# A change to a kernel

A Trainium2 kernel in raw Bass. Each change is traced through the code before it is run; then its result is given, and at the end why.

## The inputs

From the reference program:

~~~python
kernel_name = 'mk_audio_tower_d1_tok_audfeat256_r4_620835'
~~~

The reference program's inputs, by name, type and shape:

~~~text
x: float32 [128, 64, 750]
L0_tok_w: float32 [1, 64]
L0_tok_b: float32 [1]
L0_attn_Q: float32 [8, 32, 64]
L0_attn_K: float32 [8, 32, 64]
L0_attn_VO: float32 [8, 64, 64]
L0_ffn_hl_w: float32 [4, 16, 64]
L0_ffn_hl_b: float32 [4, 16]
L0_ffn_wq: float32 [4, 4, 16, 16]
L0_ffn_wk: float32 [4, 16, 16]
L0_ffn_wv: float32 [4, 16, 16]
L0_ffn_gate_w: float32 [4, 4, 64]
L0_ffn_gate_b: float32 [4, 4]
L0_ffn_ln_g: float32 [16]
L0_ffn_ln_b: float32 [16]
L0_ffn_fc1_w: float32 [16, 16]
L0_ffn_fc1_b: float32 [16]
L0_ffn_fc2_w: float32 [16, 16]
L0_ffn_fc2_b: float32 [16]
L0_ffn_fnorm_g: float32 [16]
L0_ffn_fnorm_b: float32 [16]
L0_ffn_fgate_w: float32 [4, 64]
~~~

## The kernel

This version passes the check below. Parts that the changes do not touch are left out, as marked.

~~~python
from contextlib import ExitStack
import concourse.bass as bass
from concourse import mybir
F32 = mybir.dt.float32
BF16 = mybir.dt.bfloat16
ALU = mybir.AluOpType
ACT = mybir.ActivationFunctionType
AX = mybir.AxisListType
NBATCH, NFEAT, NTIME = 128, 64, 750
KW = 8
NTOK = -(-NTIME // KW)
TP = 96
HEADS, RANK = 8, 32
NH, NE, HD = 4, 4, 16
QB = 32
WIDTH = [QB, 2 * QB, NTOK]
START = [0, QB, 3 * QB]
SROW = START[2] + NTOK
# ... lines 19 to 21 left out
def positive(v):
    return not isinstance(v, int) or v > 0
def exists(m, total):
    return not isinstance(m, int) or 0 <= m < total
# ... lines 26 to 30 left out
def audio_tower(nc, x, tok_w, tok_b, attn_q, attn_k, attn_vo, hl_w, hl_b, wq, wk, wv, gate_w, gate_b,
                ln_g, ln_b, fc1_w, fc1_b, fc2_w, fc2_b, fnorm_g, fnorm_b, fgate_w, out):
    with ExitStack() as ctx:
        def sb(name, shape, dt=F32):
            return ctx.enter_context(nc.sbuf_tensor(name, shape, dt))
        def sem(name):
            return ctx.enter_context(nc.semaphore(name))
        psum = ctx.enter_context(nc.psum_tensor("psum", [128, 8, 512], F32))
        ident_w = sb("ident_w", [128, 128])
        ident = ident_w[:, :]
# ... lines 41 to 45 left out
        vo_w = sb("vo_w", [128, HEADS // 2, NFEAT])
# ... lines 47 to 86 left out
        def tok_S(G):
            return psum[:, G % 2, 0:128]
        def tok_P():
            return psum[:, 2, 0:TP]
        def x_bank(f):
            return psum[:, 3 + f, :]
        def x_out(Q):
            return psum[0:TP, 6 + Q % 2, 0:4 * NFEAT]
        V2 = 8
        V4 = 4
        NQUAD = NBATCH // 4
        HP = HEADS // 2
        NT = 3
# ... lines 100 to 106 left out
        xn = sb("xn", [TP, V4, 4, 2, NFEAT])
        xT = sb("xT", [128, 2, 4, TP])
        kp = sb("kp", [128, 2, 4, HP, TP])
        mx = sb("mx", [128, NT, 2, HP])
        pl = sb("pl", [128, NT, 2, HP])
        pr = sb("pr", [128, NT, 2, HP])
        pu = sb("pu", [128, NT, 2, HP, NTOK])
        pT = sb("pT", [NTOK, 2, 2, HP, NT, 4, TB])
        cT = sb("cT", [128, 4, HP, TP])
# ... lines 116 to 124 left out
        at_q = sem("at_q")
        at_scored = sem("at_scored")
        at_maxed = sem("at_maxed")
        at_shifted = sem("at_shifted")
        at_exped = sem("at_exped")
        at_summed = sem("at_summed")
        at_inverted = sem("at_inverted")
        at_normed = sem("at_normed")
        at_pturned = sem("at_pturned")
        at_pT = sem("at_pT")
        at_mixed = sem("at_mixed")
        at_cT = sem("at_cT")
        at_out = sem("at_out")
        at_added = sem("at_added")
        g_made = sem("g_made")
        g_ready = sem("g_ready")
        at_Q = psum[:, 0, 0:4 * TP].rearrange("p (b t) -> p b t", b=4)
        def at_proj(half):
            return psum[:, 7 * half, 0:4 * TP].rearrange("p (b t) -> p b t", b=4)
        def at_bank(slot, par):
            return psum[:, 1 + 2 * slot + par, 0:HP * NTOK]
        def at_S(slot):
            return psum[:, 1 + 2 * slot:3 + 2 * slot, 0:HP * NTOK].rearrange("p a (h u) -> p a h u", h=HP)
        def at_P(ring):
# ... lines 149 to 156 stand in the diff
        wk_s = sb("wk_s", [HD, NH, HD])
        wvT = sb("wvT", [HD, NH, HD])
        m_s = sb("m_s", [HD, NH, NE, HD])
        aq = sb("aq", [NFEAT + 1, NE, NH, 32])
        wsx = sb("wsx", [NFEAT + 1, NH, 32])
        wtok = sb("wtok", [NFEAT + 1, 2, NH, HD])
        gT = sb("gT", [128, 2, NH * NE])
        gbb = sb("gbb", [TP, NH * NE])
        gam = sb("gam", [TP, 2, HD])
        bet = sb("bet", [TP, 2, HD])
        fc1 = sb("fc1", [NFEAT, 128])
        b1 = sb("b1", [NFEAT, 1])
        fc2 = sb("fc2", [NFEAT + 1, NFEAT])
        fgT = sb("fgT", [NFEAT, NH])
        causA = sb("causA", [QB, NE * QB], BF16)
        causB = sb("causB", [QB, NH, QB], BF16)
        l3_bn = sb("l3_bn", [TP, 4, 6])
        l3_mv = sb("l3_mv", [TP, 4, 2])
        l3_ve = sb("l3_ve", [TP, 4])
        l3_rs = sb("l3_rs", [TP, 4])
        x3T = sb("x3T", [NFEAT + 1, 4, TP])
        va = sb("va", [TP, 2, 4, NH, 32])
# ... lines 179 to 197 left out
        sxd = sb("sxd", [128, 2, 4, NH, NTOK])
# ... lines 199 to 201 left out
        pu3 = sb("pu3", [128, 2, NH, NJ, NTOK])
# ... lines 203 to 211 left out
        pT3 = sb("pT3", [NTOK, NH, NE, NJ, QB])
# ... lines 213 to 221 left out
        S = {n: sem(n) for n in names3.split()}
# ... lines 223 to 229 left out
        F_ = psum[:, 0, :]
        def front_bank(g, e):
            return psum[:, (e + 1) % 4 if isinstance(g, int) and g == 0 else 0, 0:4 * TP]
        SJ = [psum[:, 2, NH * WIDTH[1]:NH * (WIDTH[1] + WIDTH[0])].rearrange("p (n u) -> p n u", n=NH),
              psum[:, 2, 0:NH * WIDTH[1]].rearrange("p (n u) -> p n u", n=NH),
              psum[:, 1, 0:NH * WIDTH[2]].rearrange("p (n u) -> p n u", n=NH)]
        CT = psum[:, 5, 0:NE * TP]
        C3 = psum[0:TP, 5, :].rearrange("p (e n c) -> p e n c", n=NH, c=32)
        R0, R1 = psum[:, 6, :], psum[:, 7, :]
        def P3(n):
            return psum[0:NTOK, 3 + n % 2, 0:NJ * 128]
# ... lines 241 to 243 left out
        def _(sp):
            def load(G):
                for p in range(GP):
                    slot = GP * (G % 2) + p
                    if positive(GQ * (G - 2) + p // 2 + 1):
# ... lines 249 to 254 left out
            for par in range(2):
                sp.dma_start(vo_w[64 * par:64 * par + 64, :, :],
                               attn_vo.rearrange("(hp par) d e -> par d hp e", par=2)[par]).then_inc(attn_loaded, 16)
# ... lines 258 to 260 left out
            for n in range(NH):
# ... lines 262 to 266 left out
                slow(b1[rows, :], fc1_b.rearrange("(i o) -> i o", o=1))
# ... lines 268 to 281 left out
            def store(g, g2, quad):
                sp.wait_ge(ho_made, g + 1)
                sp.dma_start(quad.rearrange("b t f -> t b f"),
                             ho[0:NTOK, g2, :].rearrange("t (b f) -> t b f", b=4)).then_inc(out_done[g2], 16)
# ... lines 286 to 291 left out
        def _(pool):
# ... lines 293 to 301 left out
            pool.affine_select(out=ident, in_=ident, compare_op=ALU.not_equal, fill=1.0,
                               base=0, pattern=[[-1, 128]], channel_multiplier=1).then_inc(pool_own, 1)
            for par in range(2):
                pool.memset(pick[:, par, 16 * par:16 * par + 16], 1.0).then_inc(picked, 1)
            pool.wait_ge(picked, 2)
            for par in range(2):
                k = pick[:, par, 16 * par:16 * par + 16]
# ... lines 309 to 311 left out
            for par in range(2):
                k = pick[:, par, 16 * par:16 * par + 16]
                pool.affine_select(out=k, in_=k, compare_op=ALU.is_ge, fill=0.0, base=KW - 1,
                                   pattern=[[KW, 16]], channel_multiplier=-1).then_inc(picked, 1)
            def ln_power(g):
                pool.wait_ge(ln_var, g + 1)
                if positive(g):
                    pool.wait_ge(ln_done, g)
                pool.tensor_tensor(ln_rs[:, 0:4], ln_ve[:, 0:4], neg_half[:, 0:4], ALU.pow).then_inc(ln_rstd, 1)
            def ln_apply(g, r):
                pool.wait_ge(ln_agg, g + 1)
                pool.tensor_tensor(xc[:, :, :], h[:, bass.ds(4 * g, 4), :], bcast(ln_mv[:, :, 0], 2, NFEAT),
                                   ALU.subtract).then_inc(ln_cent, 1)
                pool.wait_ge(ln_cent, g + 1)
                pool.wait_ge(ln_rstd, g + 1)
                if positive(4 * (g - V4)):
                    pool.wait_ge(at_mixed, 4 * (g - V4) + 4)
                elif not isinstance(g, int) or g == V4:
                    pool.wait_ge(at_mixed, 4)
                for a in range(2):
                    ins = pool.tensor_tensor(xn[:, r, :, a, :], xc[:, :, :], bcast(ln_rs[:, :], 2, NFEAT), ALU.mult)
                ins.then_inc(ln_done, 1)
            def norm_p(s, j):
                pool.wait_ge(at_inverted, s + 1)
                p = pu[:, j, :, :, :].rearrange("p a b u -> p (a b) u")
                pool.tensor_tensor(p, p, bcast(pr[:, j, :, :].rearrange("p a b -> p (a b)"), 2, NTOK),
                                   ALU.mult).then_inc(at_normed, 1)
            def attention(g, r):
                for j in range(NT):
# ... lines 341 to 349 stand in the diff
                ln_apply(g, g)
            pool.wait_ge(x_pooled, NQUAD)
            pool.memset(sxd[:, :, :, :, :], 0.0).then_inc(zeroed4, 1)
            pool.memset(pu3[:, :, :, :, :], 0.0).then_inc(zeroed4, 1)
            pool.memset(causA[:, :], 0.0).then_inc(causal_set, 1)
            pool.memset(causB[:, :, :], 0.0).then_inc(causal_set, 1)
            pool.wait_ge(causal_set, 2)
            cA = causA[:, :].rearrange("p (e t) -> p e t", e=NE)
            pool.affine_select(out=cA, in_=cA, compare_op=ALU.not_equal, fill=1.0, base=0,
                               pattern=[[0, NE], [-1, QB]], channel_multiplier=1).then_inc(causal_set, 1)
            pool.affine_select(out=causB[:, :, :], in_=causB[:, :, :], compare_op=ALU.is_ge, fill=MASKED, base=0,
                               pattern=[[0, NH], [-1, QB]], channel_multiplier=1).then_inc(causal_set, 1)
            pool.wait_ge(causal_set, 4)
            for r in range(V4):
                attention(r, r)
            with pool.Fori(1, NQUAD // V4 - 1) as q:
                for r in range(V4):
                    attention(V4 * q + r, r)
            def power3(g):
                pool.wait_ge(ln3_var, g + 1)
                pool.tensor_tensor(l3_rs[:, 0:4], l3_ve[:, 0:4], neg_half[:, 0:4], ALU.pow).then_inc(ln3_rstd, 1)
            def guard(m, v, g):
# ... lines 372 to 388 left out
            def norm_affine(g, g2, k, mul, mid, done, dst):
# ... lines 390 to 393 left out
                pool.tensor_tensor(dst[:, g2, :].rearrange("p (a d) -> p a d", d=HD), y, bcast(bet[:, k, :], 1, 16),
                                   ALU.add).then_inc(done, 1)
            def residual(g, g2):
                pool.wait_ge(t_made, g + 1)
                pool.tensor_tensor(ft[:, g2, :], ft[:, g2, :], fx[:, g2, :], ALU.add).then_inc(z_made, 1)
            def finish(g, g2, half):
# ... lines 400 to 406 left out
                if positive(half):
                    pool.wait_ge(out_done[g2], 16 * half)
                pool.tensor_tensor(ho[:, g2, :].rearrange("p (b f) -> p b f", b=4), fo[:, g2, :].rearrange("p (b f) -> p b f", b=4),
                                   h[:, bass.ds(4 * g, 4), :], ALU.add).then_inc(ho_made, 1)
            def experts(q):
                for v in range(V2):
                    m, g = V2 * q + v, 2 * q + v // 4
                    def rest(s):
                        G, g2 = 2 * q + (v - s) // 4, (v - s) // 4 % 2
                        if (v - s) % 4 or not exists(G, NQUAD):
# ... lines 417 to 437 left out
                    if exists(m - 2, NBATCH):
                        guard(m - 2, (v - 2) % V2, 2 * q + (v - 2) // 4)
                    if v % 4 == 3 and exists(g + 2, NQUAD):
# ... lines 441 to 443 left out
            for r in range(V4 - 1):
                attention(NQUAD - V4 + r, r)
            power3(0)
            power3(1)
            attention(NQUAD - 1, V4 - 1)
# ... lines 449 to 459 left out
        def _(pe):
            def turn(G, Q, f):
                n = GQ * G + Q
                if positive(n):
                    pe.wait_ge(x_scaled, 3 * (n - 1) + f + 1)
                for i in range(4):
                    pair, c = (f, i) if f < 2 else (i // 2, 4 + i % 2)
                    mm = pe.transpose(x_bank(f)[:, 128 * i:128 * i + 128],
                                      xs[:, GP * (G % 2) + 2 * Q + pair, 128 * c:128 * c + 128], ident)
# ... lines 469 to 472 left out
            def tok_score(G, p):
                pe.wait_ge(x_loaded[GP * (G % 2) + p], 16 * (G // 2) + 16)
                if p == 0 and positive(G - 1):
                    pe.wait_ge(tok_shifted, G - 1)
                for par in range(2):
                    i = 2 * p + par
                    for jj in range(3):
                        c = 2 * jj + par
# ... lines 481 to 485 left out
            def pool_x(n):
                pe.wait_ge(x_scaled, 3 * n + 3)
                if positive(n - 1):
                    pe.wait_ge(h_pooled, n - 1)
                for par in range(2):
                    for jj in range(3):
                        mm = pe.matmul(x_out(n)[32 * jj:32 * jj + 32, :], pick[:, par, :], xt[:, n % 2, :, 2 * jj + par, :, :],
                                       start=(par == 0), stop=(par == 1))
                mm.then_inc(x_pooled, 1)
            def tok_turn(G):
                pe.wait_ge(tok_normed, G + 1)
                if positive(G):
                    pe.wait_ge(tok_ready, G)
                pe.transpose(tok_P(), tok_e[:, :, :].rearrange("p w k -> p (w k)"), ident[0:TP, 0:TP]).then_inc(tok_turned, 1)
# ... lines 500 to 523 left out
            for half in range(2):
                for i in range(2):
                    for par in range(2):
                        hd = 2 * (2 * i + half) + par
                        mm = pe.matmul(psum[64 * half:64 * half + 64, 0, 64 * (2 * i + par):64 * (2 * i + par) + 64],
                                       k_w[:, hd, :], q_w[:, hd, :], start=True, stop=True)
            mm.then_inc(g_made, 1)
            pe.wait_ge(ff_loaded, FF_LOADS)
            for n in range(NH):
                for e in range(NE):
                    c = HD * (NE * n + e)
                    mm = pe.matmul(psum[0:HD, 1, c:c + HD], wq_s[:, n, e, :], wk_s[:, n, :], start=True, stop=True)
            mm.then_inc(w_made, 1)
            pe.wait_ge(w_read, 1)
            for n in range(NH):
                pe.matmul(psum[0:NFEAT + 1, 1, 64 * n:64 * n + 64], whl[:, n, :], m_s[:, n, :, :].rearrange("p e d -> p (e d)"),
                          start=True, stop=True)
                pe.matmul(psum[0:NFEAT + 1, 2, HD * n:HD * n + HD], whl[:, n, :], wvT[:, n, :], start=True, stop=True)
                mm = pe.matmul(psum[0:NFEAT + 1, 2, 64 + HD * n:64 + HD * n + HD], whl[:, n, :], ident[0:HD, 0:HD],
                               start=True, stop=True)
            mm.then_inc(w_made, 1)
            pe.wait_ge(w_read, 4)
            pe.wait_ge(g_ready, 1)
            def turn_x(g, r):
# ... lines 548 to 559 stand in the diff
                    rows = slice(64 * half, 64 * half + 64)
                    mm = pe.matmul(at_proj(half), g_w[rows, i, :], xT[rows, r % 2, :, :], start=True, stop=True)
                mm.then_inc(at_projected, 1)
            def score_room(g, j):
                s = NT * g + j
                if j == 0:
                    pe.wait_ge(at_q, 4 * g + 4)
                if positive(s - 1):
                    pe.wait_ge(at_shifted, s - 1)
            def score(g, r, j):
                for b in range(4):
                    for par in range(2):
                        rows = slice(64 * par, 64 * par + 64)
                        mm = pe.matmul(at_bank((r + j) % 2, par)[TB * b:TB * b + TB, :],
# ... lines 574 to 662 stand in the diff
            with pe.Fori(1, NQUAD // V4 - 1) as q:
                for r in range(V4):
                    attention(V4 * q + r, r)
            pe.wait_ge(causal_set, 4)
            def front_turn(g, g2):
                if positive(g):
                    pe.wait_ge(f_qc, 4 * g)
                pe.wait_ge(ln3_done, g + 1)
                pe.transpose(F_[:, 0:TP], xn3[:, 0:2, :].rearrange("p b f -> p (b f)"), ident[0:TP, 0:TP])
                for b in range(1, 4):
                    mm = pe.transpose(F_[0:NFEAT, TP * b:TP * b + TP], xn3[:, b, :], ident[0:TP, 0:TP])
                mm.then_inc(f_turned, 1)
            def front_sx(g, g2):
                pe.wait_ge(f_xT, g + 1)
                pe.matmul(F_[:, 0:4 * TP], wsx[:, :, :].rearrange("p n d -> p (n d)"),
                          x3T[:, :, :].rearrange("p b t -> p (b t)"), start=True, stop=True).then_inc(f_sx, 1)
            def front_tok(g, g2):
                pe.wait_ge(f_diag, g + 1)
                for b in range(4):
                    mm = pe.matmul(F_[0:TP, 128 * b:128 * b + 128], x3T[:, b, :], wtok[:, :, :, :].rearrange("p a n d -> p (a n d)"),
                                   start=True, stop=True)
                mm.then_inc(f_tok, 1)
            def front_q(g, g2, e):
                if isinstance(g, int) and g == 0:
                    if e == 3:
                        pe.wait_ge(f_va, 1)
                elif e == 0:
# ... lines 690 to 694 left out
            def score3(m, g, v):
# ... lines 696 to 698 left out
                if positive(m):
# ... lines 700 to 708 left out
            def turn_p3(m, v, n):
                if n == 0:
                    pe.wait_ge(s_exped, m + 1)
                if positive(4 * m + n - 1):
                    pe.wait_ge(p_copied, 4 * m + n - 1)
                for j in range(NJ):
                    mm = pe.transpose(P3(n)[:, 128 * j:128 * j + 128], pu3[:, v % 2, n, j, :], ident)
                mm.then_inc(p_turned, 1)
            def mix3(m, v):
                pe.wait_ge(p_copied, 4 * m + 4)
                if positive(m):
                    pe.wait_ge(c_normed, m)
                for n in range(NH):
                    mm = pe.matmul(CT[32 * n:32 * n + 32, :], va[0:NTOK, v // 4, v % 4, n, :],
                                   pT3[:, n, :, :, :].rearrange("p e j t -> p (e j t)"), start=True, stop=True)
                mm.then_inc(p_mixed, 1)
            def turn_c(m):
                pe.wait_ge(c_copied, m + 1)
                for e in range(NE):
                    mm = pe.transpose(C3[:, e, :, :].rearrange("p n c -> p (n c)"), ct3[:, e, :], ident)
                mm.then_inc(c_turned, 1)
            def gate_turn(g, g2, half):
                if half == 0:
                    pe.wait_ge(c_guarded, 4 * g + 4)
                    if positive(g):
# ... lines 734 to 736 left out
                for b in range(2):
                    o = o3[:, g2, 2 * half + b, :, :, :].rearrange("p n e d -> p (n e d)")
                    for hp in range(2):
                        mm = pe.transpose(R0[:, TP * (2 * b + hp):TP * (2 * b + hp + 1)], o[:, 128 * hp:128 * hp + 128],
                                          ident[0:TP, 0:TP])
                mm.then_inc(r0_turned, 1)
            def gate_logits(g, g2):
                pe.wait_ge(r0_copied, 2 * g + 2)
                for b in range(4):
                    for hp in range(2):
                        mm = pe.matmul(R0[0:TP, 16 * b:16 * b + 16], oT[:, b // 2, 2 * (b % 2) + hp, :], gT[:, hp, :],
                                       start=(hp == 0), stop=(hp == 1))
                mm.then_inc(r0_gated, 1)
            def turn_rest(g, g2, src, ready, done):
                pe.wait_ge(ready, g + 1)
                pe.transpose(R1[:, 0:TP], src[:, g2, 0:128], ident[0:TP, 0:TP])
                for b in range(1, 4):
                    mm = pe.transpose(R1[0:NFEAT, TP * b:TP * b + TP], src[:, g2, 64 * b:64 * b + 64], ident[0:TP, 0:TP])
# ... lines 755 to 770 left out
            def experts(q):
                for v in range(V2):
                    m, g, f2 = V2 * q + v, 2 * q + v // 4, (v // 4 + 1) % 2
                    more = exists(g + 1, NQUAD)
                    def rest(s, half=0):
                        G, g2 = 2 * q + (v - s) // 4, (v - s) // 4 % 2
                        if (v - s) % 4 or not exists(G, NQUAD):
                            return
                        if s == 6:
                            gate_turn(G, g2, half)
                        if s == 7:
                            gate_logits(G, g2)
                        if s == 13:
                            if positive(G - 1):
# ... lines 785 to 788 left out
                        if s == 19:
                            last = min(G + 2, NQUAD) if isinstance(G, int) else G + 2
# ... lines 791 to 794 left out
                    if exists(m - 1, NBATCH):
                        turn_p3(m - 1, (v - 1) % V2, 0)
                        turn_p3(m - 1, (v - 1) % V2, 1)
                    if v % 4 == 1 and more:
                        front_sx(g + 1, f2)
                    if exists(m, NBATCH):
                        score3(m, g, v)
                    if exists(m - 2, NBATCH):
# ... lines 803 to 808 left out
                    if exists(m - 1, NBATCH):
                        turn_p3(m - 1, (v - 1) % V2, 2)
                    if v % 4 == 2 and more:
                        front_q(g + 1, f2, 0)
                    if v % 4 == 3 and more:
# ... lines 814 to 816 left out
                    if v % 4 == 1 and exists(G13, NQUAD):
                        layer1(G13, (v - 13) // 4 % 2)
                    if exists(m - 1, NBATCH):
                        turn_p3(m - 1, (v - 1) % V2, 3)
                    if v % 4 == 0 and more:
                        front_turn(g + 1, f2)
                    if v % 4 == 1 and more:
                        front_tok(g + 1, f2)
                    rest(19)
                    if v % 4 == 2 and more:
                        front_q(g + 1, f2, 1)
                    if v % 4 == 3 and more:
                        front_q(g + 1, f2, 3)
                    if exists(m - 1, NBATCH):
                        mix3(m - 1, (v - 1) % V2)
            for r in range(V4):
                attention(NQUAD - V4 + r, r)
            pe.wait_ge(at_q, HP * NQUAD)
# ... lines 835 to 839 left out
            pe.wait_ge(at_shifted, NT * NQUAD)
            for e in range(NE):
                front_q(0, 0, e)
            pe.wait_ge(at_added, 2 * NQUAD)
# ... lines 844 to 852 left out
        def _(act):
# ... lines 854 to 856 left out
            def copy_tok(G):
                act.wait_ge(tok_turned, G + 1)
                if positive(GQ * G):
                    act.wait_ge(x_scaled, 3 * GQ * G)
                act.activation(tok_pT[:, :], tok_P(), ACT.Copy).then_inc(tok_ready, 1)
            def store_h(n):
                act.wait_ge(x_pooled, n + 1)
                act.activation(h[:, 4 * n:4 * n + 4, :].rearrange("p b f -> p (b f)"), x_out(n), ACT.Copy).then_inc(h_pooled, 1)
# ... lines 865 to 875 left out
            store_h(NQUAD - 1)
            act.wait_ge(g_made, 1)
            act.activation(g_w[:, :, :].rearrange("p i c -> p (i c)"), psum[:, 0, 0:256], ACT.Copy,
                           scale=float(NFEAT) ** -0.5).then_inc(g_ready, 1)
            act.wait_ge(w_made, 1)
            act.activation(m_s[:, :, :, :].rearrange("p n e d -> p (n e d)"), psum[0:HD, 1, 0:256], ACT.Copy,
                           scale=float(HD) ** 0.5).then_inc(w_read, 1)
            act.wait_ge(w_made, 2)
            act.activation(aq[:, :, :, 0:HD].rearrange("p e n d -> p n e d"),
                           psum[0:NFEAT + 1, 1, 0:256].rearrange("p (n e d) -> p n e d", n=NH, e=NE), ACT.Copy).then_inc(w_read, 1)
            act.activation(wtok[:, :, :, :].rearrange("p a n d -> p (a n d)"), psum[0:NFEAT + 1, 2, 0:128], ACT.Copy).then_inc(w_read, 1)
            act.activation(wsx[:, :, 0:HD], psum[0:NFEAT + 1, 2, 64:128].rearrange("p (n d) -> p n d", n=NH), ACT.Copy).then_inc(w_read, 1)
            def copy_xT(g, r):
                act.wait_ge(at_turned, g + 1)
                act.activation(xT[:, r % 2, :, :].rearrange("p b t -> p (b t)"),
                               at_Q.rearrange("p b t -> p (b t)"), ACT.Copy).then_inc(at_xT, 1)
            def copy_k(g, r, i):
                act.wait_ge(at_projected, 2 * g + i + 1)
                for half in range(2):
                    act.activation(kp[:, r % 2, :, 2 * i + half, :], at_proj(half), ACT.Copy).then_inc(at_q, 1)
            def exp_s(s, j):
# ... lines 897 to 945 stand in the diff
            for r in range(V4):
                attention(r, r)
            with act.Fori(1, NQUAD // V4 - 1) as q:
                for r in range(V4):
                    attention(V4 * q + r, r)
            def front_xT(g):
                act.wait_ge(f_turned, g + 1)
                act.activation(x3T[0:NFEAT, :, :].rearrange("p b t -> p (b t)"), F_[0:NFEAT, 0:4 * TP], ACT.Copy).then_inc(f_xT, 1)
            def front_diag(g, g2):
                act.wait_ge(f_sx, g + 1)
                for n in range(NH):
                    rows = slice(32 * n, 32 * n + 32)
                    ins = act.activation(sxd[rows, g2, :, n, :], F_[rows, 0:4 * TP].rearrange("p (b t) -> p b t", b=4)[:, :, 0:NTOK],
                                         ACT.Copy)
                ins.then_inc(f_diag, 1)
            def front_q(g, g2, e):
                act.wait_ge(f_q, 4 * g + e + 1)
                act.activation(q3[:, g2, :, :, e, :], front_bank(g, e).rearrange("p (b j t) -> p b j t", b=4, j=NJ),
                               ACT.Copy).then_inc(f_qc, 1)
            def exp3(m, v):
                act.wait_ge(s_shifted, m + 1)
# ... lines 967 to 970 left out
            def copy_p3(m, n):
                act.wait_ge(p_turned, 4 * m + n + 1)
                if n == 0 and positive(m):
                    act.wait_ge(p_mixed, m)
                act.activation(pT3[:, n, :, :, :].rearrange("p e j t -> p j e t"), P3(n).rearrange("p (j e t) -> p j e t", j=NJ, e=NE),
                               ACT.Copy).then_inc(p_copied, 1)
            def copy_ct(m):
                act.wait_ge(p_mixed, m + 1)
                act.activation(ct3[:, :, :].rearrange("p e t -> p (e t)"), CT, ACT.Copy).then_inc(c_copied, 1)
            def experts(q):
                for v in range(V2):
                    m, g, f2 = V2 * q + v, 2 * q + v // 4, (v // 4 + 1) % 2
                    more = exists(g + 1, NQUAD)
                    def rest(s, half=0):
                        G, g2 = 2 * q + (v - s) // 4, (v - s) // 4 % 2
                        if (v - s) % 4 or not exists(G, NQUAD):
                            return
                        if s == 6:
                            act.wait_ge(r0_turned, 2 * G + half + 1)
                            act.activation(oT[:, half, :, :].rearrange("p a t -> p (a t)"), R0[:, 0:4 * TP],
                                           ACT.Copy).then_inc(r0_copied, 1)
# ... lines 992 to 994 left out
                        if s == 13:
                            act.wait_ge(r1_fxt, G + 1)
                            act.activation(fxT[:, g2, :], R1[0:NFEAT, 0:4 * TP], ACT.Copy).then_inc(r1_fxc, 1)
                        if s == 19:
                            act.wait_ge(r1_fot, G + 1)
                            act.activation(foT[:, g2, :], R1[0:NFEAT, 0:4 * TP], ACT.Copy).then_inc(r1_foc, 1)
# ... lines 1001 to 1003 left out
                    if exists(m - 2, NBATCH):
                        copy_ct(m - 2)
                    if exists(m - 1, NBATCH):
                        copy_p3(m - 1, 0)
                        copy_p3(m - 1, 1)
                    if v % 4 == 1 and more:
# ... lines 1010 to 1012 left out
                    if exists(m - 1, NBATCH):
                        copy_p3(m - 1, 2)
                    if v % 4 == 2 and more:
                        front_q(g + 1, f2, 0)
                    if v % 4 == 3 and more:
# ... lines 1018 to 1020 left out
                    if v % 4 == 1 and exists(G13, NQUAD):
                        g2 = (v - 13) // 4 % 2
                        act.wait_ge(r1_fc1, G13 + 1)
                        act.activation(hx[:, g2, :], R1[0:NFEAT, 0:4 * TP], ACT.Relu, bias=b1[:, :]).then_inc(r1_hx, 1)
                    if exists(m - 1, NBATCH):
                        copy_p3(m - 1, 3)
                    if exists(m, NBATCH):
                        exp3(m, v)
                    if v % 4 == 0 and more:
                        front_xT(g + 1)
                    if v % 4 == 2 and more:
                        front_q(g + 1, f2, 1)
                    if v % 4 == 3 and more:
# ... lines 1034 to 1037 left out
            for r in range(V4):
                attention(NQUAD - V4 + r, r)
# ... lines 1040 to 1054 left out
        def _(dve):
            def soft_tok(G):
# ... lines 1057 to 1060 left out
                dve.tensor_scalar(tok_mb[:, :], tok_m[:, :], tokb[:, :], None, ALU.add).then_inc(tok_biased, 1)
                dve.wait_ge(tok_biased, G + 1)
                if positive(G):
                    dve.wait_ge(tok_turned, G)
                dve.scalar_tensor_tensor(out=tok_e[:, :, :], in0=s, scalar=tokb[:, :], in1=bcast(tok_mb[:, :], 2, KW),
                                         op0=ALU.add, op1=ALU.subtract).then_inc(tok_shifted, 1)
            def norm_tok(G):
                dve.wait_ge(tok_exped, G + 1)
                dve.tensor_reduce(tok_l[:, :], tok_e[:, :, :], AX.X, ALU.add).then_inc(tok_summed, 1)
# ... lines 1070 to 1073 left out
            def scale_x(G, Q, f):
# ... lines 1075 to 1081 left out
                if f == 0 and positive(n - 1):
# ... lines 1083 to 1113 left out
            def ln_stats(g, part):
                if part == 0:
                    for b in range(4):
                        ins = dve.bn_stats(ln_bn[:, b, :], h[:, bass.ds(4 * g + b, 1), :].rearrange("p o f -> p (o f)"))
                    ins.then_inc(ln_stat, 1)
                else:
                    dve.wait_ge(ln_stat, g + 1)
                    if positive(g):
                        dve.wait_ge(ln_done, g)
                    dve.memset(spot[:, :], 0.0)
                    for b in range(4):
                        ins = dve.bn_aggr(ln_mv[:, b, :], ln_bn[:, b, :])
                    ins.then_inc(ln_agg, 1)
                    dve.wait_ge(ln_agg, g + 1)
                    dve.tensor_scalar(ln_ve[:, 0:4], ln_mv[:, 0:4, 1], EPS_LN, None, ALU.add).then_inc(ln_var, 1)
            def shift(s, r, j):
                sc = at_S((r + j) % 2)
                dve.wait_ge(at_scored, s + 1)
                dve.tensor_reduce(mx[:, j, :, :], sc, AX.X, ALU.max).then_inc(at_maxed, 1)
                dve.wait_ge(at_maxed, s + 1)
                if positive(2 * (s - NT) + 2):
                    dve.wait_ge(at_pturned, 2 * (s - NT) + 2)
                dve.tensor_tensor(pu[:, j, :, :, :], sc, bcast(mx[:, j, :, :], 3, NTOK), ALU.subtract).then_inc(at_shifted, 1)
            def sums(s, j):
                dve.wait_ge(at_exped, s + 1)
                dve.tensor_reduce(pl[:, j, :, :], pu[:, j, :, :, :], AX.X, ALU.add).then_inc(at_summed, 1)
                dve.wait_ge(at_summed, s + 1)
                if positive(s - NT + 1):
                    dve.wait_ge(at_normed, s - NT + 1)
                dve.reciprocal(pr[:, j, :, :], pl[:, j, :, :]).then_inc(at_inverted, 1)
# ... lines 1144 to 1150 stand in the diff
                    if exists(s, NT * NQUAD):
# ... lines 1152 to 1166 stand in the diff
                for r in range(V4):
                    attention(V4 * q + r, r)
            dve.wait_ge(ff_loaded, FF_LOADS)
            def stats3(g):
                for b in range(4):
                    ins = dve.bn_stats(l3_bn[:, b, :], h[:, bass.ds(4 * g + b, 1), :].rearrange("p o f -> p (o f)"))
                ins.then_inc(ln3_stat, 1)
                dve.wait_ge(ln3_stat, g + 1)
                dve.memset(spot[:, :], 0.0)
                for b in range(4):
                    ins = dve.bn_aggr(l3_mv[:, b, :], l3_bn[:, b, :])
                ins.then_inc(ln3_agg, 1)
                dve.wait_ge(ln3_agg, g + 1)
                dve.tensor_scalar(l3_ve[:, 0:4], l3_mv[:, 0:4, 1], EPS_LN, None, ALU.add).then_inc(ln3_var, 1)
            def apply3(g):
                dve.wait_ge(ln3_rstd, g + 1)
                if positive(g):
                    dve.wait_ge(f_turned, g)
                for b in range(4):
                    ins = dve.tensor_scalar(xn3[:, b, :], h[:, bass.ds(4 * g + b, 1), :].rearrange("p o f -> p (o f)"),
                                            l3_mv[:, b, 0:1], l3_rs[:, b:b + 1], ALU.subtract, ALU.mult)
                ins.then_inc(ln3_done, 1)
            def front_va(g, g2):
                dve.wait_ge(f_tok, g + 1)
                if positive(4 * (g - 1)):
# ... lines 1192 to 1196 left out
                if isinstance(g, int) and g == 0:
# ... lines 1198 to 1203 left out
            def mix_experts(g, g2):
                dve.wait_ge(g_mul, g + 1)
                dve.tensor_reduce(yy[:, g2, :].rearrange("p (a d) -> p a d", d=HD),
                                  o3[:, g2, :, :, :, :].rearrange("p b n e d -> p (b n) d e"), AX.X, ALU.add).then_inc(g_sum, 1)
                dve.wait_ge(g_sum, g + 1)
                y = yy[:, g2, :].rearrange("p (b c) -> p b c", b=4)
                dve.tensor_tensor(y, y, bcast(resid[:, :, :].rearrange("p n d -> p (n d)"), 1, 4), ALU.add).then_inc(y_made, 1)
# ... lines 1211 to 1215 left out
            def shift3(m, v):
                dve.wait_ge(s_maxed, m + 1)
                if positive(4 * (m - 1)):
# ... lines 1219 to 1226 left out
            def norm3(m, v, g):
                dve.wait_ge(c_inv, m + 1)
                if positive(g - 1):
# ... lines 1230 to 1232 left out
            def centre(g, g2, k, src, made, summed, cent):
                dve.wait_ge(made, g + 1)
                y = src[:, g2, :].rearrange("p (a d) -> p a d", d=HD)
                dve.tensor_reduce(st[:, g2, k, 0, :], y, AX.X, ALU.add).then_inc(summed, 1)
                dve.wait_ge(summed, g + 1)
                dve.scalar_tensor_tensor(out=yc[:, g2, k, :].rearrange("p (a d) -> p a d", d=HD), in0=bcast(st[:, g2, k, 0, :], 2, HD),
                                         scalar=-1.0 / HD, in1=y, op0=ALU.mult, op1=ALU.add).then_inc(cent, 1)
            def variance(g, g2, k, sq, var, eps):
                dve.wait_ge(sq, g + 1)
                dve.tensor_reduce(st[:, g2, k, 1, :], ysq[:, g2, k, :].rearrange("p (a d) -> p a d", d=HD), AX.X, ALU.add).then_inc(var, 1)
                dve.wait_ge(var, g + 1)
                dve.tensor_scalar(st[:, g2, k, 2, :], st[:, g2, k, 1, :], 1.0 / HD, EPS_FF, ALU.mult, ALU.add).then_inc(eps, 1)
# ... lines 1245 to 1248 left out
            def gate_shift(g, g2):
                dve.wait_ge(r0_gated, g + 1)
                l = gl[:, g2, :].rearrange("p (b c) -> p b c", b=4)
                dve.tensor_tensor(l, R0[0:TP, 0:64].rearrange("p (b c) -> p b c", b=4), bcast(gbb[:, :], 1, 4), ALU.add).then_inc(g_added, 1)
# ... lines 1253 to 1257 left out
            def gate_sum(g, g2):
                dve.wait_ge(g_exped, g + 1)
                dve.tensor_reduce(gs[:, g2, :], ge[:, g2, :].rearrange("p (a e) -> p a e", e=NE), AX.X, ALU.add).then_inc(g_summed, 1)
# ... lines 1261 to 1277 left out
            def head_sum(g, g2):
                dve.wait_ge(fl_exped, g + 1)
                dve.tensor_reduce(fs[:, g2, :], fe[:, g2, :].rearrange("p (b n) -> p b n", b=4), AX.X, ALU.add).then_inc(fl_summed, 1)
                dve.wait_ge(fl_summed, g + 1)
                dve.reciprocal(fr[:, g2, :], fs[:, g2, :]).then_inc(fl_inv, 1)
            def experts(q):
                for v in range(V2):
                    m, g, f2 = V2 * q + v, 2 * q + v // 4, (v // 4 + 1) % 2
                    more = exists(g + 1, NQUAD)
                    def rest(s):
                        G, g2 = 2 * q + (v - s) // 4, (v - s) // 4 % 2
                        if (v - s) % 4 or not exists(G, NQUAD):
# ... lines 1290 to 1315 left out
                    if v % 4 == 0 and more:
                        apply3(g + 1)
                    if v % 4 == 2 and more:
                        front_va(g + 1, f2)
                    if exists(m, NBATCH):
                        maximum3(m, v)
                    if exists(m - 2, NBATCH):
                        invert3(m - 2, (v - 2) % V2)
                    if exists(m, NBATCH):
                        shift3(m, v)
                    if exists(m - 2, NBATCH):
                        norm3(m - 2, (v - 2) % V2, 2 * q + (v - 2) // 4)
                    if v % 4 == 3 and exists(g + 2, NQUAD):
# ... lines 1329 to 1331 left out
            for r in range(V4 - 1):
                attention(NQUAD - V4 + r, r)
            dve.wait_ge(at_added, 4)
# ... lines 1335 to 1337 left out
            attention(NQUAD - 1, V4 - 1)
            attention(NQUAD, 0)
            attention(NQUAD + 1, 1)
            dve.wait_ge(at_added, 2 * NQUAD)
# ... lines 1342 to 1354 left out
def kernel(**inputs):
# ... lines 1356 to 1364 left out
    args.append(nc.dram_tensor("out_h", (NBATCH, NTOK, NFEAT), F32, kind="ExternalOutput").ap())
# ... lines 1366 to 1368 left out
~~~

## The check

Each version is built for the chip and then run in the instruction-level simulator with its race detector on. The run must end, and the outputs must be finite and agree with the reference within bounds. A version can fail by a data race, a semaphore race, a deadlock, NaN or inf, wrong values, a read of memory that it has not written, or a refusal by the build. The simulator fills memory that was never written with NaN and refuses most reads of bytes that still belong to an earlier tile.

## Change 1, to the kernel above

~~~diff
--- before.py
+++ after.py
@@ -149,8 +149,10 @@
             return psum[0:NTOK, 5 + ring, :]
         def at_C(ring):
             return psum[:, 5 + ring, 0:HP * TP]
-        def at_O(half):
-            return psum[0:TP, 6, 0:2 * NFEAT]
+        def last_two(g):
+            return isinstance(g, int) and g >= NQUAD - 2
+        def at_O(g, half):
+            return psum[0:TP, 7 if last_two(g) else 7 * half, 4 * TP:4 * TP + 2 * NFEAT]
         NJ = 3
         whl = sb("whl", [HD, NH, NFEAT + 1])
         wq_s = sb("wq_s", [HD, NH, NE, HD])
@@ -341,9 +343,9 @@
                     s = NT * g + j
                     if exists(s - 1, NT * NQUAD):
                         norm_p(s - 1, (j - 1) % NT)
+                    if j == 0 and exists(g + 2, NQUAD):
+                        ln_power(g + 2)
                     if j == 1 and exists(g + 2, NQUAD):
-                        ln_power(g + 2)
-                    if j == 2 and exists(g + 2, NQUAD):
                         ln_apply(g + 2, (r + 2) % V4)
             for g in range(2):
                 ln_power(g)
@@ -548,12 +550,16 @@
                 pe.wait_ge(ln_done, g + 1)
                 if positive(4 * g):
                     pe.wait_ge(at_q, 4 * g)
+                if exists(g - 3, NQUAD):
+                    pe.wait_ge(at_added, 2 * (g - 3) + 1)
                 for b in range(4):
                     mm = pe.transpose(at_Q[:, b, :], xn[:, r, b, :, :].rearrange("p a f -> p (a f)"), ident[0:TP, 0:TP])
                 mm.then_inc(at_turned, 1)
             def project(g, r, i):
                 if i == 0:
                     pe.wait_ge(at_xT, g + 1)
+                    if exists(g - 3, NQUAD):
+                        pe.wait_ge(at_added, 2 * (g - 3) + 2)
                 else:
                     pe.wait_ge(at_q, 4 * g + 2)
                 for half in range(2):
@@ -574,89 +580,87 @@
                                        xT[rows, r % 2, b, TB * j:TB * j + TB], kp[rows, r % 2, b, :, 0:NTOK],
                                        start=True, stop=True)
                 mm.then_inc(at_scored, 1)
-            def turn_p(s, j, par, ring):
+            def turn_p(g, j, par):
+                s = NT * g + j
                 pe.wait_ge(at_normed, s + 1)
-                room = 2 * s + par - (0 if (j, par) in ((1, 1), (2, 0)) else 1)
-                if positive(room):
-                    pe.wait_ge(at_pT, room)
+                if j == 1:
+                    if exists(g - 1, NQUAD):
+                        pe.wait_ge(at_cT, 4 * (g - 1) + 3 + par)
+                    else:
+                        pe.wait_ge(at_pT, 1 + par)
+                elif j == 2:
+                    pe.wait_ge(at_pT, 2 * s - 1 + par)
+                elif exists(g - 1, NQUAD):
+                    pe.wait_ge(at_cT, 4 * (g - 1) + 1 + par)
                 for hp in range(HP):
-                    mm = pe.transpose(at_P(ring)[:, 128 * hp:128 * hp + 128], pu[:, j, par, hp, :], ident)
+                    mm = pe.transpose(at_P(par)[:, 128 * hp:128 * hp + 128], pu[:, j, par, hp, :], ident)
                 mm.then_inc(at_pturned, 1)
-            def mix(g, r, b, ring):
-                if b == 0:
+            def mix(g, r, b):
+                if b < 2:
                     pe.wait_ge(at_pT, 2 * NT * g + 2 * NT)
-                elif b == 1 and exists(g + 1, NQUAD):
-                    pe.wait_ge(at_pT, 2 * NT * g + 2 * NT + 1)
-                elif b == 2:
-                    pe.wait_ge(at_cT, 4 * g + 2)
-                elif b == 3:
-                    pe.wait_ge(at_cT, 4 * g + 1)
-                    if exists(g + 1, NQUAD):
-                        pe.wait_ge(at_pT, 2 * NT * g + 2 * NT + 2)
+                elif exists(g + 1, NQUAD):
+                    pe.wait_ge(at_pT, 2 * NT * g + 2 * NT + b - 1)
+                else:
+                    pe.wait_ge(at_cT, 4 * g + b - 1)
                 for par in range(2):
-                    mm = pe.matmul(at_C(ring)[64 * par:64 * par + 64, :], xn[0:NTOK, r, b, 0, :],
+                    mm = pe.matmul(at_C(b % 2)[64 * par:64 * par + 64, :], xn[0:NTOK, r, b, 0, :],
                                    pT[:, r % 2, par, :, :, b, :], start=True, stop=True)
                 mm.then_inc(at_mixed, 1)
             def give_out(g, half):
                 pe.wait_ge(at_cT, 4 * g + 4)
-                if half == 1:
-                    pe.wait_ge(at_added, 2 * g + 1)
+                if last_two(g):
+                    pe.wait_ge(at_added, 2 * g + half)
+                else:
+                    pe.wait_ge(at_q, 4 * g + 12)
                 for b in (2 * half, 2 * half + 1):
                     for hp in range(HP):
-                        mm = pe.matmul(at_O(half)[:, NFEAT * (b % 2):NFEAT * (b % 2) + NFEAT], cT[:, b, hp, :], vo_w[:, hp, :],
+                        mm = pe.matmul(at_O(g, half)[:, NFEAT * (b % 2):NFEAT * (b % 2) + NFEAT], cT[:, b, hp, :], vo_w[:, hp, :],
                                        start=(hp == 0), stop=(hp == HP - 1))
                 mm.then_inc(at_out, 1)
             def attention(g, r):
                 more, now, before, past = (exists(g + d, NQUAD) for d in (1, 0, -1, -2))
-                s, r1, b1 = NT * g, (r + 1) % V4, (r - 1) % V4
+                r1, b1 = (r + 1) % V4, (r - 1) % V4
                 if now:
-                    score_room(g, 0)
+                    score(g, r, 0)
+                if past:
+                    give_out(g - 2, 0)
+                    give_out(g - 2, 1)
+                if before:
+                    turn_p(g - 1, 1, 0)
+                    turn_p(g - 1, 1, 1)
+                if now:
+                    score_room(g, 1)
                 if more:
                     turn_x(g + 1, r1)
                 if now:
-                    score(g, r, 0)
+                    score(g, r, 1)
                 if before:
-                    if past:
-                        pe.wait_ge(at_cT, 4 * (g - 2) + 3)
-                    turn_p(s - 2, 1, 0, 0)
-                if past:
-                    give_out(g - 2, 0)
-                if before:
-                    turn_p(s - 2, 1, 1, 0)
-                if now:
-                    score_room(g, 1)
+                    turn_p(g - 1, 2, 0)
                 if more:
                     project(g + 1, r1, 0)
+                if before:
+                    turn_p(g - 1, 2, 1)
                 if now:
-                    score(g, r, 1)
-                if past:
-                    give_out(g - 2, 1)
-                if before:
-                    turn_p(s - 1, 2, 0, 0)
+                    score_room(g, 2)
                 if more:
                     project(g + 1, r1, 1)
                 if now:
-                    score_room(g, 2)
+                    score(g, r, 2)
                 if before:
-                    if past:
-                        pe.wait_ge(at_added, 2 * (g - 2) + 2)
-                    turn_p(s - 1, 2, 1, 1)
+                    mix(g - 1, b1, 0)
+                    mix(g - 1, b1, 1)
                 if now:
-                    score(g, r, 2)
-                    turn_p(s, 0, 0, 0)
+                    turn_p(g, 0, 0)
+                    turn_p(g, 0, 1)
+                if more:
+                    score_room(g + 1, 0)
                 if before:
-                    mix(g - 1, b1, 0, 1)
-                    mix(g - 1, b1, 1, 0)
-                if now:
-                    if before:
-                        pe.wait_ge(at_cT, 4 * (g - 1) + 1)
-                    turn_p(s, 0, 1, 1)
-                if before:
-                    mix(g - 1, b1, 2, 0)
-                    mix(g - 1, b1, 3, 1)
+                    mix(g - 1, b1, 2)
+                    mix(g - 1, b1, 3)
             turn_x(0, 0)
             for i in range(2):
                 project(0, 0, i)
+            score_room(0, 0)
             pe.wait_ge(h_pooled, NQUAD)
             for r in range(V4):
                 attention(r, r)
@@ -897,49 +901,48 @@
                 act.wait_ge(at_shifted, s + 1)
                 p = pu[:, j, :, :, :].rearrange("p a b u -> p (a b u)")
                 act.activation(p, p, ACT.Exp).then_inc(at_exped, 1)
-            def copy_pT(g, r, j, par, ring):
+            def copy_pT(g, r, j, par):
                 s = NT * g + j
                 act.wait_ge(at_pturned, 2 * s + par + 1)
                 if j == 0 and par == 0 and exists(g - 2, NQUAD):
                     act.wait_ge(at_mixed, 4 * (g - 2) + 4)
                 act.activation(pT[:, r % 2, par, :, j, :, :].rearrange("p h b t -> p h (b t)"),
-                               at_P(ring).rearrange("p (h c) -> p h c", h=HP), ACT.Copy).then_inc(at_pT, 1)
-            def copy_cT(g, b, ring):
+                               at_P(par).rearrange("p (h c) -> p h c", h=HP), ACT.Copy).then_inc(at_pT, 1)
+            def copy_cT(g, b):
                 act.wait_ge(at_mixed, 4 * g + b + 1)
                 if b == 0 and positive(2 * g):
                     act.wait_ge(at_out, 2 * g)
-                act.activation(cT[:, b, :, :].rearrange("p a t -> p (a t)"), at_C(ring), ACT.Copy).then_inc(at_cT, 1)
+                act.activation(cT[:, b, :, :].rearrange("p a t -> p (a t)"), at_C(b % 2), ACT.Copy).then_inc(at_cT, 1)
             def attention(g, r):
                 more, now, before = (exists(g + d, NQUAD) for d in (1, 0, -1))
                 s, r1, b1 = NT * g, (r + 1) % V4, (r - 1) % V4
                 if before:
                     exp_s(s - 1, 2)
+                    copy_pT(g - 1, b1, 1, 0)
+                    copy_pT(g - 1, b1, 1, 1)
                 if more:
                     copy_xT(g + 1, r1)
-                if before:
-                    copy_pT(g - 1, b1, 1, 0, 0)
-                    copy_pT(g - 1, b1, 1, 1, 0)
-                if more:
-                    copy_k(g + 1, r1, 0)
                 if now:
                     exp_s(s, 0)
                 if before:
-                    copy_pT(g - 1, b1, 2, 0, 0)
+                    copy_pT(g - 1, b1, 2, 0)
+                if more:
+                    copy_k(g + 1, r1, 0)
+                if before:
+                    copy_pT(g - 1, b1, 2, 1)
                 if more:
                     copy_k(g + 1, r1, 1)
-                if before:
-                    copy_pT(g - 1, b1, 2, 1, 1)
                 if now:
                     exp_s(s + 1, 1)
-                    copy_pT(g, r, 0, 0, 0)
                 if before:
-                    copy_cT(g - 1, 0, 1)
-                    copy_cT(g - 1, 1, 0)
+                    copy_cT(g - 1, 0)
+                    copy_cT(g - 1, 1)
                 if now:
-                    copy_pT(g, r, 0, 1, 1)
+                    copy_pT(g, r, 0, 0)
+                    copy_pT(g, r, 0, 1)
                 if before:
-                    copy_cT(g - 1, 2, 0)
-                    copy_cT(g - 1, 3, 1)
+                    copy_cT(g - 1, 2)
+                    copy_cT(g - 1, 3)
             copy_xT(0, 0)
             for i in range(2):
                 copy_k(0, 0, i)
@@ -1144,7 +1147,7 @@
             def add_out(g, half):
                 dve.wait_ge(at_out, 2 * g + half + 1)
                 hm = h[:, bass.ds(4 * g + 2 * half, 2), :]
-                dve.tensor_tensor(hm, at_O(half).rearrange("p (b f) -> p b f", b=2), hm, ALU.add).then_inc(at_added, 1)
+                dve.tensor_tensor(hm, at_O(g, half).rearrange("p (b f) -> p b f", b=2), hm, ALU.add).then_inc(at_added, 1)
             def attention(g, r):
                 for j in range(NT):
                     s = NT * g + j
@@ -1152,15 +1155,19 @@
                         shift(s, r, j)
                     if exists(s - 1, NT * NQUAD):
                         sums(s - 1, (j - 1) % NT)
-                    if j < 2 and exists(g - 2, NQUAD):
-                        add_out(g - 2, j)
-                    if j < 2 and exists(g + 2, NQUAD):
-                        ln_stats(g + 2, j)
+                    if j == 0 and exists(g - 2, NQUAD):
+                        add_out(g - 2, 0)
+                        add_out(g - 2, 1)
+                    if j == 0 and exists(g + 2, NQUAD):
+                        ln_stats(g + 2, 1)
+                    if j == 2 and exists(g + 3, NQUAD):
+                        ln_stats(g + 3, 0)
             ln_stats(0, 0)
             ln_stats(0, 1)
             dve.wait_ge(h_pooled, NQUAD)
             ln_stats(1, 0)
             ln_stats(1, 1)
+            ln_stats(2, 0)
             for r in range(V4):
                 attention(r, r)
             with dve.Fori(1, NQUAD // V4 - 1) as q:
~~~

### Trace

1. The hunks in order.
 - `at_O(half)` becomes `at_O(g, half)`: from bank 6, columns 0:128, to bank 0 or 7, columns 384:512, with bank 7 for both halves of groups 30 and 31.
 - Pool: `ln_power(g+2)` moves to j=0 and `ln_apply(g+2)` to j=1 (`ln_rs`, `xc`, `xn`).
 - PE `turn_x` and `project`: new `at_added` waits.
 - PE `turn_p`, `mix`, `give_out`: rings fixed by `par` and `b % 2` (banks 5, 6), new waits on `at_pT`, `at_cT`, `at_q`, `at_added`.
 - PE `attention` is reordered; `score_room(0, 0)` comes before the loop.
 - ACT: `copy_pT` and `copy_cT` lose `ring`; reordered.
 - DVE: both `add_out` at j=0, `ln_stats(g+2, 1)` at j=0, `ln_stats(g+3, 0)` at j=2, and a new `ln_stats(2, 0)` in the prologue.

2. Shape of `at_O`. 4·TP = 384 and 384+128 = 512, so it ends exactly at the end of a 2 KiB bank. PE writes and DVE reads PSUM; the tensor_tensor has one PSUM input, `hm` being SBUF. A symbolic g makes `last_two` False, right for loop groups (give_out 2..25). Groups 30 and 31 reach both engines as integers. Legal.

3. Does bank 0 or 7 collide between `give_out(g-2)` and the projection? Before writing, `give_out(G)` waits `at_q` 4G+12, which for G=g-2 is 4g+4: all four `copy_k` reads for group g are done, and `copy_xT(g)` is earlier on ACT. The next writer of bank 0 is `turn_x(g+1)`, which waits `at_added` 2(g-2)+1, so `add_out(g-2,0)` has read it. `project(g+1,0)` writes banks 0 and 7 and waits 2(g-2)+2. ACT's reads follow `at_turned` or `at_projected`, hence those waits too. For G=0: `at_q` 12 is met in attention(1), and `turn_x(3)` waits `at_added` 1. For G=29: `at_q` 128 is the final count. No two engines overlap in either bank.

4. First-matmul flags: the Trainium skill's PSUM page says a start clears the bits of the whole bank over the quadrants written. Each `give_out` pair of b runs its four hp matmuls consecutively, with `start=(hp == 0)`, and the bank's other residents are finished. The first b's sums are complete before the second b's start clears bits. Holds.

5. Groups 30, 31 in bank 7: half 0 waits `at_added` 2g, half 1 waits 2g+1. At g=30 these are 60 and 61; at 31, 62 and 63. DVE increments 60 after group 29's second half. So each overwrite follows its read.

6. Does group 29, still in bank 0, meet the later front stage, whose `F_` is bank 0? Where the first `front_turn` stands among lines 835 to 839 is left out, but it is after attention(31). In attention(31), PE's `turn_p(31,0,0)` waits `at_normed` 94, from `norm_p(93)`, which waits `at_inverted` 94, from `sums(93)`. On DVE `sums(93)` is at j=1, after both `add_out(29, ...)` at j=0; the Trainium skill gives VectorE a strict FIFO. So the bank 0 read is finished before PE leaves attention(31). Closed by that chain.

7. Banks 5 and 6. PE order for group G: `turn_p(G,0,0/1)`, `mix(G-1,2/3)`, `turn_p(G,1,*)`, `turn_p(G,2,*)`, `mix(G,0/1)`, `turn_p(G+1,0,*)`, `mix(G,2/3)`.
 - `turn_p(G,0,par)` waits `at_cT` 4(G-1)+1+par: the copy of mix 0 or 1.
 - `mix(G-1,2)` waits `at_pT` 6G+1 and `mix(G-1,3)` 6G+2: the copies of turn (0,0) and (0,1).
 - `turn_p(G,1,par)` waits `at_cT` 4(G-1)+3+par; for G=0, `at_pT` 1+par.
 - `turn_p(G,2,par)` waits `at_pT` 6G+3+par, exactly copy (1,par).
 - `mix(G,0/1)` waits 6G+6, after both j=2 copies.
 - `mix(31,2)` and `(31,3)` wait `at_cT` 4·31+1 and +2.
Every reuse is preceded by its read. At G=0, banks 5 and 6 held `x_bank(2)` and `x_out`; `pool_x` waited `x_scaled` and PE waits `h_pooled` NQUAD.

8. Counts: ACT copies pT in order (0,0),(0,1),(1,0),(1,1),(2,0),(2,1) per group, and PE turns in the same order, so `2*s + par + 1` matches. `shift(s)` waits `at_pturned` 2(s-3)+2, still the two turns of the same j one group before. Each counter has one incrementing engine.

9. SBUF reuse. `copy_xT(g+1)` follows `turn_x(g+1)`, after all of score(g-1). pT[g%2] is rewritten after `at_mixed` 4(g-2)+4. cT is rewritten after `at_out` 2(g-1), and both give_outs of g-2 come early in attention(g). `ln_apply(g+2)` rewrites xn slot (g+2)%4 after `at_mixed` 4(g-2)+4, produced at the end of PE attention(g-1). All covered.

10. LayerNorm. `ln_bn` is rewritten by `ln_stats(g+3,0)` after `ln_stats(g+2,1)`, which waited on its own `ln_agg`. `ln_stat` rises once per group: 0, 1, 2 in the prologue, 3 at g=0, 31 at g=28; part 1 ends with 31 at g=29. `ln_mv` and `ln_ve` are rewritten only after `ln_done` g+2. The prologue's `ln_stats(2,0)` follows the wait on `h_pooled` NQUAD. Nothing is skipped or duplicated.

11. Deadlock, middle trip g.
 - PE score(g,0) was admitted by `score_room(g,0)` in the previous trip. DVE does `shift(3g)`, and `sums(3g-1)` after ACT's `exp_s(3g-1)`, which needs only shift 3g-1. PE gives out; DVE adds both halves.
 - `turn_p(g-1,1,*)` needs `at_normed` 3g-1, from Pool's previous trip. `turn_x(g+1)` needs `ln_done` g+2, likewise previous, and the add.
 - ACT then copies (1,0),(1,1), xT, exp(3g), (2,0), k0, (2,1), k1. PE supplies turn_x, turn (2,0), project 0, turn (2,1), project 1, whose `at_q` wait needs only k0. These match.
 - mix 0 and 1 need pT 6g, available. `turn_p(g,0,0)` needs `norm_p(3g)`, from `sums(3g)`, which needs score(g,1), already issued. Pool first runs `ln_power(g+2)`, fed by DVE at j=0.
 - It also needs `at_cT` for mix 0; ACT's `exp_s(3g+1)` ahead of it needs shift 3g+1, already possible. `score_room(g+1,0)` needs `at_shifted` 3g+2 and `at_q` 4g+8, both met. mix 2 and 3 follow `copy_pT(g,0,*)`.
No cycle.

12. First trip: `ln_power(2)` needs `ln_stats(2,1)`, which needs `ln_done` 2 from Pool's prologue. `turn_p(0,0,*)` then proceeds. `ln_apply(4)` in Pool attention(2) needs `at_mixed` 4 from PE attention(1).

13. Last trips: PE attention(32) has give_out(30,1) waiting `at_added` 61; DVE attention(32) adds 30's half 0 after `sums(95)`, which needs ACT's exp of 95, first in its trip, with `at_shifted` 96 reached in attention(31). `exists(g+1)` stops `score_room(32,0)`. The interleaving of front-stage calls in the omitted tail lines cannot be traced, though the attention calls there make no new backward demand.

14. The riskiest access is the output accumulator in banks 0 and 7 beside projection and the front stage. It is closed by the `at_q` 4g+12 and `at_added` waits and, for group 29, by `at_normed` 94. Every ring and counter checked agrees, so the forecast is a pass, with the residual risk in the omitted tail.

Verdict before the run: it passes the check (chance of passing: 87 in 100).

### Result

The version passed the check. It also gave the right result on a Trainium2 chip.

## Why change 1 passed

A near version failed with a data race:

~~~text
PsumBankConflict: PSUM bank conflict (core 0): PE WRITE(psum) and the earlier Activation READ(psum) both use PSUM bank 0, partitions 0-31, and nothing orders them: the earlier instruction is Activation instruction #621 and engine PE is only synchronized with Activation instructions through #620.
Prior Instruction I-7245 : ACT Activation wait:S[f_turned]>=1 out=[dt.float32@x3T_set:[[384, 64], [1, 384]]] in=[dt.float32@psum_set:[[4096, 64], [1, 384]], 0, 1, 0] func=ActivationFunctionType.Copy  update:S[f_xT]++1
[cut]
~~~

From that version to this one:

~~~diff
--- before.py
+++ after.py
@@ -150,6 +150,8 @@
         def at_C(ring):
             return psum[:, 5 + ring, 0:HP * TP]
-        def at_O(half):
-            return psum[0:TP, 7 * half, 4 * TP:4 * TP + 2 * NFEAT]
+        def last_two(g):
+            return isinstance(g, int) and g >= NQUAD - 2
+        def at_O(g, half):
+            return psum[0:TP, 7 if last_two(g) else 7 * half, 4 * TP:4 * TP + 2 * NFEAT]
         NJ = 3
         whl = sb("whl", [HD, NH, NFEAT + 1])
@@ -607,9 +609,11 @@
             def give_out(g, half):
                 pe.wait_ge(at_cT, 4 * g + 4)
-                if exists(g + 2, NQUAD):
+                if last_two(g):
+                    pe.wait_ge(at_added, 2 * g + half)
+                else:
                     pe.wait_ge(at_q, 4 * g + 12)
                 for b in (2 * half, 2 * half + 1):
                     for hp in range(HP):
-                        mm = pe.matmul(at_O(half)[:, NFEAT * (b % 2):NFEAT * (b % 2) + NFEAT], cT[:, b, hp, :], vo_w[:, hp, :],
+                        mm = pe.matmul(at_O(g, half)[:, NFEAT * (b % 2):NFEAT * (b % 2) + NFEAT], cT[:, b, hp, :], vo_w[:, hp, :],
                                        start=(hp == 0), stop=(hp == HP - 1))
                 mm.then_inc(at_out, 1)
@@ -1144,5 +1148,5 @@
                 dve.wait_ge(at_out, 2 * g + half + 1)
                 hm = h[:, bass.ds(4 * g + 2 * half, 2), :]
-                dve.tensor_tensor(hm, at_O(half).rearrange("p (b f) -> p b f", b=2), hm, ALU.add).then_inc(at_added, 1)
+                dve.tensor_tensor(hm, at_O(g, half).rearrange("p (b f) -> p b f", b=2), hm, ALU.add).then_inc(at_added, 1)
             def attention(g, r):
                 for j in range(NT):
~~~

It could most easily break at the tail. `give_out` for groups 30 and 31 belongs to `attention(32)` and `attention(33)`, after the attention calls printed before the front stage. `F_` is `psum[:, 0, :]`, and `front_xT` reads it.

The near version put half 0 of every group in bank 0 (`7 * half`) and gave groups 30 and 31 no `at_q` wait. Its message names an ACT copy waiting on `f_turned` and reading psum into `x3T`, then a PE write to bank 0 with no order. The PE instruction is cut off; likely it is `give_out` half 0 of group 30.

`7 if last_two(g) else 7 * half` moves both halves to bank 7. The printed front stage uses banks 0 to 3. `pe.wait_ge(at_added, 2 * g + half)` then keeps the halves apart, since they share columns 384:512. `copy_k(31, 1)`, the last projection read of bank 7, precedes `copy_cT(30, ...)` on ACT, so `at_cT` 4·30+4 = 124 covers it. `add_out` uses the same `at_O(g, half)`.

The rule is in the message and in the Trainium skill's PSUM page: two engines on one bank and quadrant need an order even for different columns.

The trace in hindsight. The forecast was right. Steps 5 and 6 decided it: the waits 60, 61, 62, 63 for groups 30 and 31, and `at_normed` 94 placing group 29's one bank 0 read, its half 0, before the front stage.

Two reasons are missing. Step 5 does not say that `copy_k(31, 1)` has left bank 7, which `at_cT` 124 shows. No step says that moving groups 30 and 31 out of bank 0 avoids `F_`; the near run shows that a PE write left in bank 0 with nothing ordering it after `front_xT`'s read is a bank conflict.

Step 13 rested on the left-out tail lines; the pass settles that interleaving for the simulator, and the chip gave the right result.

To carry over. When an accumulator moves into a PSUM bank that a later stage also uses, trace the pipeline's last groups separately: their drain can run after that stage has started, where the steady-state waits no longer order the bank.
